# A change to a kernel

A Trainium2 kernel in raw Bass. Each change is traced through the code before it is run; then its result is given, and at the end why.

## The kernel

This version passes the check below. Parts that the changes do not touch are left out, as marked.

~~~python
from contextlib import ExitStack
import numpy as np
import concourse.bass as bass
from concourse import mybir
F32 = mybir.dt.float32
F16 = mybir.dt.float16
BF16 = mybir.dt.bfloat16
I32 = mybir.dt.int32
U32 = mybir.dt.uint32
ALU = mybir.AluOpType
ACT = mybir.ActivationFunctionType
AX = mybir.AxisListType
P = 128
EPS = 1e-5
def at_least(eng, sem, count):
    if isinstance(count, int) and count <= 0:
        return
    eng.wait_ge(sem, count)
def lm_tower(nc, x, table, proj, Wq, bq, Wk, bk, Wv, bv, Wg, bg, We, be, W1, b1, W2, b2, Wp, bp, gamma, beta, out):
    B, S = x.shape
    VOCAB, RANK = table.shape
    D = proj.shape[0]
    G, E = We.shape[0], We.shape[2]
    H = W1.shape[3]
    NT = B * S // P
    TOKENS = NT * P
    CB = S // P
    DR = D - P
    D1 = D + 1
    EX = G * E
    K = 2
    HC = H // P
    C = 1 + G
    SLOTS = 4
# ... lines 35 to 41 stand in the diff
    x_rows = nc.dram_tensor("x_rows", [TOKENS, ROW], F32).ap()
    y_rows = nc.dram_tensor("y_rows", [K * TOKENS + SLOTS * P, D], F32).ap()
    with ExitStack() as ctx:
        def sb(name, shape, dt=F32):
            return ctx.enter_context(nc.sbuf_tensor(name, shape, dt))
        def sem(name):
            return ctx.enter_context(nc.semaphore(name))
        diff = sb("diff", [P, P])
        ident = sb("ident", [P, P])
        before = sb("before", [P, P], BF16)
# ... lines 52 to 62 stand in the diff
        qkv = sb("qkv", [D // 2, 3, 2, D1])
        AT_m = sb("AT_m", [P, D1])
        AT_r = sb("AT_r", [DR + 1, D1])
        WvT_m = sb("WvT_m", [P, D])
        WvT_r = sb("WvT_r", [DR + 1, D])
        gate_m = sb("gate_m", [P, C, 4])
        gate_r = sb("gate_r", [DR, C, 4])
        gate_b = sb("gate_b", [P, C, 4])
# ... lines 71 to 86 left out
        gram_r = sb("gram_r", [DR + 1, 2, D1])
# ... lines 88 to 96 left out
        ve = sb("ve", [P, 3, CB])
        sd = sb("sd", [P, 3, CB])
# ... lines 99 to 109 stand in the diff
        second = sb("second", [P, NT, G])
        gmax2 = sb("gmax2", [P, NT])
        sel = sb("sel", [P, K, NT, EX])
        both = sb("both", [P, NT, EX], BF16)
        wg_ = sb("wg_", [P, NT, G])
# ... lines 115 to 127 stand in the diff
        placed = sb("placed", [P, K, NT, EX])
        slot_f = sb("slot_f", [P, K * NT])
# ... lines 130 to 138 stand in the diff
        dest_i = [sb(f"dest_i{u}", [P, 1], I32) for u in range(SLOTS)]
        xg = [sb(f"xg{u}", [P, ROW]) for u in range(SLOTS)]
# ... lines 141 to 147 left out
        ys = sb("ys", [P, K, NT, D])
        room = ys[:, 0, :, :].rearrange("p i d -> p (i d)").bitcast(F16)
        hot_lane = room[:, 0:K * NT * P].rearrange("p (m l) -> p m l", l=P)
        hot_tile = room[:, K * NT * P:K * NT * (P + ST)].rearrange("p (m t) -> p m t", t=ST)
# ... lines 152 to 158 stand in the diff
        pY = [ctx.enter_context(nc.psum_tensor(f"pY{u}", [P, 512], F32)) for u in range(2)]
        ps_low = pA[0][:, 0:P]
        ps_lg = pA[0][:, P:P + NT * C * 4]
# ... lines 162 to 165 left out
        ps_gm, ps_gr = pX[0][:, 0:D1], pX[0][0:DR + 1, D1:2 * D1]
        ps_vm, ps_vr = pX[1][:, 0:D], pX[1][0:DR + 1, D:2 * D]
        ps_bm, ps_br = pY[0][:, 0:D], pY[0][0:DR + 1, D:2 * D]
        ps_o = pY[1][:, 0:CB * D].rearrange("p (c d) -> p c d", c=CB)
        ps_am, ps_ar = pX[0][:, 0:D1], pX[0][0:DR + 1, D1:2 * D1]
        ps_wm, ps_wr = pX[1][:, 0:D], pX[1][0:DR + 1, D:2 * D]
        ps_pr = pY[0][:, 0:D]
        ps_2m, ps_2r = pY[0][:, D:D + EX], pY[0][0:DR, D + EX:D + 2 * EX]
        ps_2p = pY[1][0:EX, 0:D]
# ... lines 175 to 180 stand in the diff
        proj_in, qkv_in, gate_in, tail_in, b2_in, b2p_in = (sem(n) for n in (
            "proj_in", "qkv_in", "gate_in", "tail_in", "b2_in", "b2p_in"))
        consts, idle_set = sem("consts"), sem("idle_set")
        dve_done = sem("dve_done")
        masks = sem("masks")
        setup_mm, setup_ev = sem("setup_mm"), sem("setup_ev")
        low_mm, low_ev = sem("low_mm"), sem("low_ev")
        h_mm, h_ev, h_norm = sem("h_mm"), sem("h_ev"), sem("h_norm")
        var1, sd1, var2, sd2 = (sem(n) for n in ("var1", "sd1", "var2", "sd2"))
        xT_mm, xT_ev = sem("xT_mm"), sem("xT_ev")
        gram_mm, gram_ev = sem("gram_mm"), sem("gram_ev")
        gv_mm, gv_ev = sem("gv_mm"), sem("gv_ev")
        bb_mm, bb_ev = sem("bb_mm"), sem("bb_ev")
        att_mm, h2_done, x2_done = sem("att_mm"), sem("h2_done"), sem("x2_done")
        x2_out = sem("x2_out")
        x2T_mm, x2T_ev = sem("x2T_mm"), sem("x2T_ev")
        logits = sem("logits")
        lg_ready, lg_exp = sem("lg_ready"), sem("lg_exp")
        picked, counted = sem("picked"), sem("counted")
        hot, hot_t, inv_mm, routed, pool_done, slots_known, ends_known, experts_known, proj_twice = (sem(n) for n in (
            "hot", "hot_t", "inv_mm", "routed", "pool_done", "slots_known", "ends_known", "experts_known", "proj_twice"))
        resid = sem("resid")
        token_copied, dest_copied, pool_passed = sem("token_copied"), sem("dest_copied"), sem("pool_passed")
        tok_in = [sem(f"tok_in{u}") for u in range(SLOTS)]
        w_in = [sem(f"w_in{u}") for u in range(SLOTS)]
        sent = [sem(f"sent{u}") for u in range(SLOTS)]
        xs_mm, xs_ev, up_mm, gelu_done, down_mm, y_ev = (sem(n) for n in (
            "xs_mm", "xs_ev", "up_mm", "gelu_done", "down_mm", "y_ev"))
        moe_done = sem("moe_done")
        ys_in = [sem(f"ys_in{b}") for b in range(B)]
        y1w, mix_done, mixT_mm, mixT_ev, proj_mm, fin_done, fin_out = (sem(n) for n in (
            "y1w", "mix_done", "mixT_mm", "mixT_ev", "proj_mm", "fin_done", "fin_out"))
        var3, sd3, root_step, norm3, z_done, gam_done = (sem(n) for n in (
# ... lines 214 to 223 left out
        def tiles_in_use(eng):
            eng.wait_ge(experts_known, 1)
# ... lines 226 to 228 left out
        def _(sp):
            with nc.allow_non_contiguous_dma(reason="small weights and ids"):
# ... lines 231 to 233 left out
                for n, (w, b) in enumerate(((Wv, bv), (Wk, bk), (Wq, bq))):
                    sp.dma_start(qkv[:, n, :, 0:D], w.rearrange("(p a) d -> p a d", a=2)).then_inc(qkv_in, 16)
                    sp.dma_start(qkv[:, n, :, D:D1], b.rearrange("(p a o) -> p a o", a=2, o=1)).then_inc(qkv_in, 16)
                we = We.rearrange("g d e -> d g e")
                sp.dma_start(gate_m[:, 0, :], Wg[0:P, :]).then_inc(gate_in, 16)
                sp.dma_start(gate_r[:, 0, :], Wg[P:D, :]).then_inc(gate_in, 16)
                sp.dma_start(gate_m[:, 1:C, :], we[0:P]).then_inc(gate_in, 16)
                sp.dma_start(gate_r[:, 1:C, :], we[P:D]).then_inc(gate_in, 16)
                sp.dma_start(gate_b[:, 0, :], bg.partition_broadcast(P)).then_inc(gate_in, 16)
                sp.dma_start(gate_b[:, 1:C, :], be.partition_broadcast(P)).then_inc(gate_in, 16)
# ... lines 244 to 252 left out
            sp.wait_ge(setup_ev, 4)
            sp.dma_start(Wp_r[DR:DR + EX, :], b2p[:, :]).then_inc(b2p_in, 16)
            sp.wait_ge(experts_known, 1)
# ... lines 256 to 282 left out
            for b in range(B):
                sp.wait_ge(fin_done, b + 1)
                sp.dma_start(out_b[b], fin[:, CB * b:CB * b + CB, :]).then_inc(fin_out, 16)
            sp.wait_ge(fin_out, 16 * B)
        @block.gpsimd
        def _(pool):
            iota = dict(allow_small_or_imprecise_dtypes=True)
            pool.iota(diff[:, :], [[1, P]], base=0, channel_multiplier=-1, **iota).then_inc(consts, 1)
            pool.wait_ge(ids_in, 16)
            for i in range(NT):
                pool.indirect_dma_start(emb[:, i, :], None, table, bass.IndirectOffsetOnAxis(
# ... lines 294 to 330 stand in the diff
                pool.wait_ge(token_copied, t + 1)
                pool.sem_inc(pool_passed, 1)
                pool.indirect_dma_start(xg[u][:, :], None, x_rows, bass.IndirectOffsetOnAxis(
                    ap=token_i[u][:, :].bitcast(U32), axis=0)).then_inc(tok_in[u], 16)
# ... lines 335 to 340 stand in the diff
                at_least(pool, sent[u], 16 * i)
                pool.tensor_copy(dest_i[u][:, :], dest_of[:, bass.ds(t, 1)]).then_inc(dest_copied, 1)
# ... lines 343 to 361 left out
            for b in range(B):
                tiles = slice(CB * b, CB * b + CB)
                pool.wait_ge(gam_done, b + 1)
                pool.tensor_tensor(fin[:, tiles, :], fin[:, tiles, :], h2[:, tiles, :], ALU.add).then_inc(fin_done, 1)
        @block.scalar
        def _(act):
            def copy(dst, src, s=None):
# ... lines 369 to 385 stand in the diff
                    act.wait_ge(low_mm, b + 1)
                    at_least(act, h_mm, b - 1)
                    copy(lowT[:, b % 2, :], ps_low, low_ev)
                if stage(s, 1):
                    b = s - 1
                    act.wait_ge(gv_mm, b + 1)
# ... lines 392 to 397 stand in the diff
                    for c in range(CB):
                        copy(h[:, CB * b + c, :], ps_h[c], h_ev)
                if stage(s, 2):
                    b = s - 2
                    act.wait_ge(x2T_mm, b + 1)
# ... lines 403 to 411 stand in the diff
                    at_least(act, att_mm, b - 1)
                    copy(bb_m[:, b % 2, :], ps_bm)
                    copy(bb_r[:, b % 2, :], ps_br, bb_ev)
                if stage(s, 0):
# ... lines 416 to 418 left out
                    copy(gram_m[:, b % 2, :], ps_gm)
                    copy(gram_r[:, b % 2, :], ps_gr, gram_ev)
                    act.wait_ge(xT_mm, b + 1)
# ... lines 422 to 441 stand in the diff
                at_least(act, down_mm, t - 1)
                nc.scalar.activation(hT[v][:, :], pA[v][:, 0:H], ACT.Gelu).then_inc(gelu_done, 1)
# ... lines 444 to 448 left out
            used = tiles_in_use(act)
            with act.Fori(FULL, ROUNDS) as i:
# ... lines 451 to 457 stand in the diff
            def turned_mix(j):
                act.wait_ge(mixT_mm, j + 1)
                at_least(act, proj_mm, j - 1)
                copy(mixT_m[:, j % 2, :], pX[j % 2][:, 0:P])
                copy(mixT_r[:, j % 2, :], pX[j % 2][0:DR + EX + 1, P:2 * P], mixT_ev)
# ... lines 463 to 470 left out
            for b in range(B):
                act.wait_ge(var3, b + 1)
                nc.scalar.activation(sd[:, 2, :], ve[:, 2, :], ACT.Sqrt).then_inc(sd3, 1)
# ... lines 474 to 479 left out
                for c in range(CB):
                    nc.scalar.activation(fin[:, CB * b + c, :], ps_y[b % 3][c], ACT.Identity, bias=nm[:, c:c + 1],
                                         scale=rs[:, 2, c:c + 1]).then_inc(z_done, 1)
# ... lines 483 to 485 left out
        def _(dve):
            made = [0]
            def link(ins):
                made[0] += 1
                ins.then_inc(dve_done, 1)
                dve.wait_ge(dve_done, made[0])
# ... lines 492 to 494 left out
            nc.vector.memset(idle[:, :], 1.0).then_inc(idle_set, 1)
            nc.vector.memset(x2[:, :, D:ROW], 1.0)
            nc.vector.memset(mixw[:, :, D + EX:D + EX + 1], 1.0)
            link(nc.vector.memset(xh[:, :, :, D:D1], 1.0))
            nc.vector.memset(carry[:, :, 0:1], 0.0)
            dve.wait_ge(consts, 1)
# ... lines 501 to 520 stand in the diff
                    for c in range(CB):
                        dve.wait_ge(h_ev, CB * b + c + 1)
                        ins = nc.vector.bn_stats(stats[:, 0, c, :], h[:, CB * b + c, :])
                    link(ins)
# ... lines 525 to 527 left out
                    at_least(dve, xT_mm, b - 1)
                    for c in range(CB):
# ... lines 530 to 535 stand in the diff
                    dve.wait_ge(att_mm, b + 1)
                    nc.vector.tensor_tensor(h2[:, tiles, :], ps_o, h[:, tiles, :], ALU.add).then_inc(h2_done, 1)
                    dve.wait_ge(h2_done, b + 1)
                    for c in range(CB):
                        ins = nc.vector.bn_stats(stats[:, 1, c, :], h2[:, CB * b + c, :])
                    link(ins)
                    for c in range(CB):
                        ins = nc.vector.bn_aggr(mv[:, 1, c, :], stats[:, 1, c, :])
                    link(ins)
                    rsqrt(1, var2, sd2, b + 1)
                    for c in range(CB):
# ... lines 547 to 605 stand in the diff
                                 place[:, :, :].unsqueeze(1).to_broadcast([P, K, NT, EX]), ALU.mult))
            link(V.tensor_reduce(slot_f[:, :], placed[:, :, :, :].rearrange("p k i e -> p (k i) e"), AX.X, ALU.add))
            link(V.tensor_copy(slot_i[:, :], slot_f[:, :]))
            V.tensor_scalar(slot_t[:, 0, :], slot_i[:, :], 7, None, ALU.arith_shift_right)
            link(V.tensor_scalar(slot_t[:, 1, :], slot_i[:, :], P - 1, None, ALU.bitwise_and))
# ... lines 611 to 638 stand in the diff
            link(V.tensor_copy(wsel[:, :, :], sel[:, 0, :, :]))
            link(V.tensor_tensor(mixw[:, :, D:D + EX], placed[:, 0, :, :], placed[:, 1, :, :], ALU.add))
            def turned(t, v):
                dve.wait_ge(xs_mm, t + 1)
                at_least(dve, up_mm, t - 1)
                V.tensor_copy(xs_m[v][:, :], pX[v][:, 0:P])
                V.tensor_copy(xs_r[v][:, :], pX[v][0:DR + 1, P:2 * P]).then_inc(xs_ev, 1)
            turned(0, 0)
            turned(1, 1)
            def body(t, u, i):
# ... lines 649 to 652 left out
                V.tensor_copy(yo[u][:, :], pY[v][:, 0:D]).then_inc(y_ev, 1)
# ... lines 654 to 664 left out
            def times_gamma(b):
                dve.wait_ge(z_done, CB * b + CB)
                tiles = slice(CB * b, CB * b + CB)
                V.tensor_tensor(fin[:, tiles, :], fin[:, tiles, :], gam[:, :].unsqueeze(1).to_broadcast([P, CB, D]),
                                ALU.mult).then_inc(gam_done, 1)
            def mix(i):
                dve.wait_ge(y1w, i + 1)
                V.scalar_tensor_tensor(out=mixw[:, i, 0:D], in0=ys[:, 1, i, :], scalar=wk[:, 1, i:i + 1],
                                       in1=ys[:, 0, i, :], op0=ALU.mult, op1=ALU.add).then_inc(mix_done, 1)
            for i in range(2 * CB):
                mix(i)
            for b in range(B):
                for c in range(CB):
                    dve.wait_ge(proj_mm, CB * b + c + 1)
                    ins = V.bn_stats(stats[:, 0, c, :], ps_y[b % 3][c])
                link(ins)
                for c in range(CB):
                    ins = V.bn_aggr(mv[:, 2, c, :], stats[:, 0, c, :])
# ... lines 683 to 687 left out
                V.reciprocal(rs[:, 2, :], sd[:, 2, :]).then_inc(root_step, 1)
# ... lines 689 to 695 left out
                V.reciprocal(rs[:, 2, :], tn[:, 2, :]).then_inc(root_step, 1)
                dve.wait_ge(root_step, 3 * b + 3)
                V.scalar_tensor_tensor(out=nm[:, :], in0=mv[:, 2, :, 0], scalar=-1.0, in1=rs[:, 2, :],
                                       op0=ALU.mult, op1=ALU.mult).then_inc(norm3, 1)
            times_gamma(B - 1)
        @block.tensor
        def _(pe):
            def two(out_ap, m_l, m_r, r_l, r_r):
                pe.matmul(out_ap, m_l, r_l, start=True, stop=False)
                return pe.matmul(out_ap, m_r, r_r, start=False, stop=True)
            pe.wait_ge(masks, 2)
            half = ident[0:D // 2, 0:D // 2]
            pe.wait_ge(proj_twice, 1)
            for a in range(2):
# ... lines 710 to 722 stand in the diff
                    pe.wait_ge(gathered[b], 16 * CB)
                    at_least(pe, low_ev, b)
                    pe.transpose(ps_low, emb[:, CB * b:CB * b + CB, :].rearrange("p c r -> p (c r)"),
                                 ident[:, :]).then_inc(low_mm, 1)
                if stage(s, 1):
# ... lines 728 to 731 left out
                    two(ps_vm, gram_m[:, q, 0:P], gram_r[:, q, 0:P], WvT_m[:, :], WvT_r[:, :])
                    two(ps_vr, gram_m[:, q, P:D1], gram_r[:, q, P:D1], WvT_m[:, :], WvT_r[:, :]).then_inc(gv_mm, 1)
# ... lines 734 to 741 left out
                if stage(s, 2):
                    b = s - 2
                    pe.wait_ge(x2_done, b + 1)
                    pe.wait_ge(xT_ev, min(b + 2, B))
                    for c in range(CB):
                        pe.transpose(ps_x2m[:, c * P:(c + 1) * P], x2[:, CB * b + c, 0:P], ident[:, :])
                        mm = pe.transpose(ps_x2r[:, c * P:(c + 1) * P], x2[:, CB * b + c, P:D], ident[:, :])
                    mm.then_inc(x2T_mm, 1)
                if stage(s, 1):
# ... lines 751 to 754 left out
                    two(ps_bm, AT_m[:, 0:P], AT_r[:, 0:P], gv_m[:, q, :], gv_r[:, q, :])
                    two(ps_br, AT_m[:, P:D1], AT_r[:, P:D1], gv_m[:, q, :], gv_r[:, q, :]).then_inc(bb_mm, 1)
                if stage(s, 2):
                    b = s - 2
# ... lines 759 to 764 stand in the diff
                                 x2T_r[:, b % 2, c * P:(c + 1) * P],
                                 gate_m[:, :, :].rearrange("p c e -> p (c e)"), gate_r[:, :, :].rearrange("p c e -> p (c e)"))
                    mm.then_inc(logits, 1)
                if stage(s, 1):
# ... lines 769 to 773 left out
                    for c in range(CB):
                        mm = two(ps_o[:, c, :], xT_m[:, q, c * P:(c + 1) * P], xT_r[:, q, c * P:(c + 1) * P],
                                 bb_m[:, q, :], bb_r[:, q, :])
# ... lines 777 to 782 stand in the diff
                    for rows, lo, hi in ((ps_gm, 0, P), (ps_gr, P, D1)):
                        for c in range(CB):
                            mm = pe.matmul(rows, xh[:, q, c, lo:hi], xh[:, q, c, :], start=(c == 0), stop=(c == CB - 1))
                    mm.then_inc(gram_mm, 1)
                    at_least(pe, x2T_ev, b - 1)
                    for c in range(CB):
                        pe.transpose(ps_xm[:, c * P:(c + 1) * P], xh[:, q, c, 0:P], ident[:, :])
                        mm = pe.transpose(ps_xr[:, c * P:(c + 1) * P], xh[:, q, c, P:D1], ident[:, :])
                    mm.then_inc(xT_mm, 1)
            pe.wait_ge(b2_in, 48)
            pe.wait_ge(bb_ev, B)
            pe.transpose(ps_2m, b2_s[:, 0:P], ident[0:EX, 0:EX])
            pe.transpose(ps_2r, b2_s[:, P:D], ident[0:EX, 0:EX]).then_inc(setup_mm, 1)
            pe.wait_ge(setup_ev, 3)
            pe.wait_ge(h2_done, B)
            two(ps_2p, b2T_m[:, :], b2T_r[:, :], Wp_m[:, :], Wp_r[0:DR, :]).then_inc(setup_mm, 1)
            pe.wait_ge(picked, 1)
# ... lines 800 to 808 stand in the diff
            mm.then_inc(inv_mm, 1)
            def turn(t, u, loads):
                v = u % 2
                pe.wait_ge(tok_in[u], loads)
                at_least(pe, xs_ev, t - 1)
                pe.transpose(pX[v][:, 0:P], xg[u][:, 0:P], ident[:, :])
                pe.transpose(pX[v][0:DR + 1, P:2 * P], xg[u][:, P:D1], ident[:, :]).then_inc(xs_mm, 1)
            def up(t, u, loads):
                v = u % 2
                pe.wait_ge(xs_ev, t + 1)
                pe.wait_ge(w_in[u], loads)
                at_least(pe, gelu_done, t - 1)
                for j in range(HC):
                    mm = two(pA[v][:, j * P:(j + 1) * P], W1_m[u][:, j::HC], W1_r[u][:, j::HC], xs_m[v][:, :], xs_r[v][:, :])
                mm.then_inc(up_mm, 1)
            def down(t, u):
# ... lines 825 to 827 left out
                for j in range(HC):
                    mm = pe.matmul(pY[v][:, 0:D], hT[v][:, j * P:(j + 1) * P], W2_s[u][:, j, :],
# ... lines 830 to 837 stand in the diff
                down(t, u)
            for u in range(SLOTS):
# ... lines 840 to 844 left out
            with pe.Fori(FULL, ROUNDS) as i:
# ... lines 846 to 848 left out
            for i in range(NT + 1):
                if i < NT:
# ... lines 851 to 853 left out
                    pe.transpose(pX[i % 2][0:DR + EX + 1, P:2 * P], mixw[:, i, P:D + EX + 1], ident[:, :]).then_inc(mixT_mm, 1)
                if i >= 1:
# ... lines 856 to 861 left out
                    two(ps_y[j // CB % 3][j % CB], mixT_m[:, j % 2, :], mixT_r[:, j % 2, :], Wp_m[:, :], Wp_r[:, :]).then_inc(proj_mm, 1)
# ... lines 863 to 879 left out
~~~

## The check

Each version is built for the chip and then run in the instruction-level simulator with its race detector on. The run must end, and the outputs must be finite and agree with the reference within bounds. A version can fail by a data race, a semaphore race, a deadlock, NaN or inf, wrong values, a read of memory that it has not written, or a refusal by the build. The simulator fills memory that was never written with NaN and refuses most reads of bytes that still belong to an earlier tile.

## Change 1, to the kernel above

~~~diff
--- before.py
+++ after.py
@@ -35,7 +35,8 @@
     ROUNDS = -(-(K * TOKENS // P + EX - 1) // SLOTS)
     ST = ROUNDS * SLOTS
     STP = ST + 2 * SLOTS
-    OWN = 24
+    OWN = 20
+    EARLY = (B - 2) * CB
     FULL = K * TOKENS // P // SLOTS
     assert (CB, RANK, K) == (2, 64, 2) and HC * P == H and S == CB * P
     ROW = 200
@@ -52,11 +53,10 @@
         ones = sb("ones", [P, P], BF16)
         lane = sb("lane", [P, P], F16)
         rank4 = sb("rank4", [P, G])
-        step128 = sb("step128", [P, NT])
-        tile_no = sb("tile_no", [P, STP])
+        tile_no = sb("tile_no", [P, 1])
         carry = sb("carry", [P, EX, NT])
         row_id = sb("row_id", [P, K, NT])
-        dump = sb("dump", [P, STP // SLOTS, SLOTS])
+        dump = sb("dump", [P, ROUNDS, SLOTS])
         ids = sb("ids", [P, NT], I32)
         proj_s = sb("proj_s", [D // 2, 2, 2, RANK])
         projT = sb("projT", [P, D])
@@ -99,11 +99,15 @@
         rs = sb("rs", [P, 3, CB])
         tn = sb("tn", [P, 3, CB])
         lg = sb("lg", [P, NT * C, 4])
+        lg_read, experts_counted, experts_mm, tokens_known = (sem(n) for n in (
+            "lg_read", "experts_counted", "experts_mm", "tokens_known"))
         lx = sb("lx", [P, NT * C, 4])
         r4 = sb("r4", [P, NT * C])
         pr = sb("pr", [P, NT, C, 4])
         pmax = sb("pmax", [P, NT, C])
         first = sb("first", [P, NT, C, 4])
+        pr_v, first_v = (a[:, :, :, :].rearrange("p i c e -> p (i c) e") for a in (pr, first))
+        pmax_v = pmax[:, :, :].rearrange("p i c -> p (i c)")
         key = sb("key", [P, NT * C, 4])
         kmax = sb("kmax", [P, NT * C])
         pg2 = sb("pg2", [P, NT, G])
@@ -115,13 +119,13 @@
         wk = sb("wk", [P, K, NT])
         total = sb("total", [P, EX, NT])
         upto = sb("upto", [P, EX, NT])
-        more = sb("more", [P, EX, NT])
+        count_i = sb("count_i", [P, 2, EX], I32)
         tiles_e = sb("tiles_e", [P, EX])
         end_e = sb("end_e", [P, EX])
         unit = sb("unit", [P, EX])
         base_e = sb("base_e", [P, EX])
-        past = sb("past", [1, STP, EX])
-        expert_f = sb("expert_f", [1, STP])
+        past = sb("past", [P, EX])
+        expert_f = sb("expert_f", [P, 1])
         expert = sb("expert", [1, STP], I32)
         tiles_used = sb("tiles_used", [1, 1], I32)
         place = sb("place", [P, NT, EX])
@@ -130,9 +134,9 @@
         slot_i = sb("slot_i", [P, K * NT], I32)
         slot_t = sb("slot_t", [P, 2, K * NT], I32)
         slot_p = sb("slot_p", [P, 2, K * NT])
-        inv = sb("inv", [P, 6, STP])
+        inv = sb("inv", [P, 4, ST])
         token_of = sb("token_of", [P, STP], I32)
-        dest_of = sb("dest_of", [P, STP], I32)
+        dest_of = sb("dest_of", [P, ST], I32)
         mixw = sb("mixw", [P, NT, D + EX + 1])
         wsel = sb("wsel", [P, NT, EX])
         token_i = [sb(f"token_i{u}", [P, 1], I32) for u in range(SLOTS)]
@@ -152,7 +156,7 @@
         mixT_m = sb("mixT_m", [P, 2, P])
         mixT_r = sb("mixT_r", [DR + EX + 1, 2, P])
         nm = sb("nm", [P, CB])
-        idle = sb("idle", [P, 1])
+        idle = sb("idle", [P, 8])
         fin = h
         pA = [ctx.enter_context(nc.psum_tensor(f"pA{u}", [P, 1024], F32)) for u in range(2)]
         pX = [ctx.enter_context(nc.psum_tensor(f"pX{u}", [P, 512], F32)) for u in range(2)]
@@ -175,6 +179,8 @@
         ps_rank = pX[0][:, 0:NT * EX].rearrange("p (i e) -> p i e", e=EX)
         ps_tot = pX[1][:, 0:NT * EX].rearrange("p (i e) -> p i e", e=EX)
         ps_inv = pY[0][:, 0:ST]
+        ps_expert_row = pY[1][0:1, 0:P]
+        ps_experts = pY[1][0:1, 0:STP]
         ps_y = [[pY[c][:, 0:D] for c in range(CB)]] + [[pA[u][:, 512 * c:512 * c + D] for c in range(CB)] for u in range(2)]
         ids_in = sem("ids_in")
         gathered = [sem(f"gathered{b}") for b in range(B)]
@@ -294,37 +300,34 @@
                     ap=ids[:, i:i + 1].bitcast(U32), axis=0)).then_inc(gathered[i // CB], 16)
             pool.iota(lane[:, :], [[1, P]], base=0, channel_multiplier=0, **iota).then_inc(consts, 1)
             pool.iota(rank4[:, :], [[-1, G]], base=G, channel_multiplier=0, **iota).then_inc(consts, 1)
-            pool.iota(step128[:, :], [[P, NT]], base=0, channel_multiplier=0, **iota).then_inc(consts, 1)
-            pool.iota(tile_no[:, :], [[1, STP]], base=0, channel_multiplier=0, **iota).then_inc(consts, 1)
+            pool.iota(tile_no[:, :], [[0, 1]], base=0, channel_multiplier=1, **iota).then_inc(consts, 1)
             pool.iota(row_id[:, 0, :], [[1, NT]], base=1, channel_multiplier=NT, **iota).then_inc(consts, 1)
             pool.iota(row_id[:, 1, :], [[-1, NT]], base=-1, channel_multiplier=-NT, **iota).then_inc(consts, 1)
-            pool.iota(dump[:, :, :], [[0, STP // SLOTS], [P, SLOTS]], base=K * TOKENS, channel_multiplier=1, **iota).then_inc(consts, 1)
-            pool.memset(inv[:, 0, ST:STP], 0.0).then_inc(consts, 1)
+            pool.iota(dump[:, :, :], [[0, ROUNDS], [P, SLOTS]], base=K * TOKENS, channel_multiplier=1, **iota).then_inc(consts, 1)
+            pool.memset(token_of[:, ST:STP], 0).then_inc(consts, 1)
             pool.wait_ge(tail_in, 48)
             pool.wait_ge(x2_done, B)
             pool.tensor_tensor(h2[:, :, :], h2[:, :, :], bet[:, :].unsqueeze(1).to_broadcast([P, NT, D]),
                                ALU.add).then_inc(resid, 1)
             pool.wait_ge(ends_known, 1)
-            pool.tensor_tensor(past[:, :, :], tile_no[0:1, :].unsqueeze(2).to_broadcast([1, STP, EX]),
-                               end_e[0:1, :].unsqueeze(1).to_broadcast([1, STP, EX]), ALU.subtract).then_inc(pool_done, 1)
+            pool.tensor_tensor(past[:, :], tile_no[:, :].to_broadcast([P, EX]), end_e[:, :], ALU.subtract).then_inc(pool_done, 1)
             pool.wait_ge(pool_done, 1)
-            pool.tensor_scalar(past[:, :, :], past[:, :, :], 0.0, None, ALU.is_ge).then_inc(pool_done, 1)
+            pool.tensor_scalar(past[:, :], past[:, :], 0.0, None, ALU.is_ge).then_inc(pool_done, 1)
             pool.wait_ge(pool_done, 2)
             width, steps = EX // 2, 2
             while width:
-                into = past[:, :, 0:width] if width > 1 else expert_f[:, :].unsqueeze(2)
-                pool.tensor_tensor(into, past[:, :, 0:width], past[:, :, width:2 * width], ALU.add).then_inc(pool_done, 1)
+                into = past[:, 0:width] if width > 1 else expert_f[:, :]
+                pool.tensor_tensor(into, past[:, 0:width], past[:, width:2 * width], ALU.add).then_inc(pool_done, 1)
                 steps += 1
                 pool.wait_ge(pool_done, steps)
                 width //= 2
-            pool.tensor_scalar(expert[:, :], expert_f[:, :], float(EX - 1), None, ALU.min)
-            pool.tensor_copy(tiles_used[:, :], end_e[0:1, EX - 1:EX]).then_inc(experts_known, 1)
+            pool.tensor_scalar(expert_f[:, :], expert_f[:, :], float(EX - 1), None, ALU.min).then_inc(experts_counted, 1)
             pool.wait_ge(slots_known, 1)
             rows = row_id[:, :, :].rearrange("p k i -> p (k i)")
             for m in range(OWN, K * NT):
                 pool.tensor_scalar(hot_tile[:, m, :], lane[:, 0:ST], slot_p[:, 0, m:m + 1], rows[:, m:m + 1],
                                    ALU.is_equal, ALU.mult).then_inc(hot_t, 1)
-            pool.wait_ge(routed, 1)
+            pool.wait_ge(tokens_known, 1)
             pool.wait_ge(x2_out, 16 * B)
             def gather(t, u):
                 pool.tensor_copy(token_i[u][:, :], token_of[:, bass.ds(t, 1)]).then_inc(token_copied, 1)
@@ -335,6 +338,7 @@
             for t in range(SLOTS + 1):
                 at_least(pool, xs_mm, t - SLOTS + 1)
                 gather(t, t % SLOTS)
+            pool.wait_ge(routed, 1)
             def body(t, u, i):
                 pool.wait_ge(xs_mm, t + 2)
                 gather(t + SLOTS + 1, (u + 1) % SLOTS)
@@ -369,17 +373,27 @@
                 ins = nc.scalar.activation(dst, src, ACT.Copy)
                 if s is not None:
                     ins.then_inc(s, 1)
+            loads = [0]
+            def load_table(function):
+                loads[0] += 1
+                nc.scalar.activation(idle[:, loads[0]:loads[0] + 1], idle[:, 0:1], function)
+            def exponentials(lo, hi):
+                act.wait_ge(lg_ready, 1 if lo == 0 else 2)
+                nc.scalar.activation(lg[:, C * lo:C * hi, :], lx[:, C * lo:C * hi, :], ACT.Exp).then_inc(lg_exp, 1)
             def halves(rows):
                 return rows.rearrange("q (p a) -> q a p", a=2)
             def turned(rows):
                 return rows.rearrange("q (a p) -> q a p", a=2)
             act.wait_ge(setup_mm, 1)
             copy(halves(projT[:, :]), turned(ps_pr), setup_ev)
-            act.wait_ge(setup_mm, 2)
-            copy(halves(WvT_m[:, :]), turned(ps_wm))
-            copy(halves(WvT_r[:, :]), turned(ps_wr))
-            nc.scalar.activation(AT_m[:, :], ps_am, ACT.Copy, scale=float(D) ** -0.5)
-            nc.scalar.activation(AT_r[:, :], ps_ar, ACT.Copy, scale=float(D) ** -0.5).then_inc(setup_ev, 1)
+            act.wait_ge(idle_set, 1)
+            load_table(ACT.Sqrt)
+            def attention_weights():
+                act.wait_ge(setup_mm, 2)
+                copy(halves(WvT_m[:, :]), turned(ps_wm))
+                copy(halves(WvT_r[:, :]), turned(ps_wr))
+                nc.scalar.activation(AT_m[:, :], ps_am, ACT.Copy, scale=float(D) ** -0.5)
+                nc.scalar.activation(AT_r[:, :], ps_ar, ACT.Copy, scale=float(D) ** -0.5).then_inc(setup_ev, 1)
             for s in range(STEPS):
                 if stage(s, 0):
                     b = s
@@ -392,6 +406,8 @@
                     at_least(act, bb_mm, b - 1)
                     copy(gv_m[:, b % 2, :], ps_vm)
                     copy(gv_r[:, b % 2, :], ps_vr, gv_ev)
+                if s >= B:
+                    load_table(ACT.Exp)
                 if stage(s, 0):
                     b = s
                     act.wait_ge(h_mm, b + 1)
@@ -403,9 +419,13 @@
                     at_least(act, logits, b - 1)
                     copy(x2T_m[:, b % 2, :], ps_x2m)
                     copy(x2T_r[:, b % 2, :], ps_x2r, x2T_ev)
+                if s == B:
+                    exponentials(0, EARLY)
                 if stage(s, 0):
                     act.wait_ge(var1, s + 1)
                     nc.scalar.activation(sd[:, 0, :], ve[:, 0, :], ACT.Sqrt).then_inc(sd1, 1)
+                if s == 0:
+                    attention_weights()
                 if stage(s, 1):
                     b = s - 1
                     act.wait_ge(bb_mm, b + 1)
@@ -422,20 +442,22 @@
                     at_least(act, att_mm, b - 1)
                     copy(xT_m[:, b % 2, :], ps_xm)
                     copy(xT_r[:, b % 2, :], ps_xr, xT_ev)
+                if s == B:
+                    load_table(ACT.Sqrt)
                 if stage(s, 1):
                     b = s - 1
                     act.wait_ge(var2, b + 1)
                     nc.scalar.activation(sd[:, 1, :], ve[:, 1, :], ACT.Sqrt).then_inc(sd2, 1)
-            act.wait_ge(idle_set, 1)
-            nc.scalar.activation(idle[:, :], idle[:, :], ACT.Exp)
             act.wait_ge(setup_mm, 3)
             copy(b2T_m[:, :], ps_2m)
             copy(b2T_r[:, :], ps_2r, setup_ev)
+            exponentials(EARLY, NT)
+            load_table(ACT.Gelu)
             act.wait_ge(setup_mm, 4)
             copy(b2p[:, :], ps_2p, setup_ev)
-            act.wait_ge(lg_ready, 1)
-            nc.scalar.activation(lg[:, :, :], lx[:, :, :], ACT.Exp).then_inc(lg_exp, 1)
-            nc.scalar.activation(idle[:, :], idle[:, :], ACT.Gelu)
+            act.wait_ge(experts_mm, 1)
+            copy(expert[:, :], ps_experts)
+            copy(tiles_used[:, :], end_e[0:1, EX - 1:EX], experts_known)
             def body(t, u):
                 v = u % 2
                 act.wait_ge(up_mm, t + 1)
@@ -451,7 +473,7 @@
                 for u in range(SLOTS):
                     with act.If(used > i * SLOTS + u):
                         body(i * SLOTS + u, u)
-            nc.scalar.activation(idle[:, :], idle[:, :], ACT.Sqrt)
+            load_table(ACT.Sqrt)
             def scaled(i):
                 act.wait_ge(ys_in[i // CB], 16)
                 nc.scalar.activation(ys[:, 0, i, :], ys[:, 0, i, :], ACT.Copy, scale=wk[:, 0, i:i + 1]).then_inc(y1w, 1)
@@ -501,20 +523,53 @@
             nc.vector.tensor_scalar(ident[:, :], diff[:, :], 0.0, None, ALU.is_equal).then_inc(masks, 1)
             dve.wait_ge(proj_in, 16)
             nc.vector.tensor_copy(proj_s[:, :, 1, :], proj_s[:, :, 0, :]).then_inc(proj_twice, 1)
-            nc.vector.tensor_scalar(before[:, :], diff[:, :], 0.0, None, ALU.is_gt).then_inc(masks, 1)
+            nc.vector.tensor_scalar(before[:, :], diff[:, :], 0.0, -1.0, ALU.is_gt, ALU.add).then_inc(masks, 1)
             def root_input(n, ready):
                 nc.vector.tensor_scalar(ve[:, n, :], mv[:, n, :, 1], EPS, 0.25, ALU.add, ALU.mult).then_inc(ready, 1)
             def newton(n):
-                for c in range(CB):
-                    ins = nc.vector.tensor_scalar(tn[:, n, c:c + 1], rs[:, n, c:c + 1], ve[:, n, c:c + 1],
-                                                  sd[:, n, c:c + 1], ALU.mult, ALU.add)
-                return ins
+                link(nc.vector.tensor_tensor(tn[:, n, :], rs[:, n, :], ve[:, n, :], ALU.mult))
+                return nc.vector.tensor_tensor(tn[:, n, :], tn[:, n, :], sd[:, n, :], ALU.add)
             def rsqrt(n, ready, root, count):
                 root_input(n, ready)
                 dve.wait_ge(root, count)
                 link(nc.vector.reciprocal(rs[:, n, :], sd[:, n, :]))
                 link(newton(n))
                 link(nc.vector.reciprocal(rs[:, n, :], tn[:, n, :]))
+            V = nc.vector
+            def probabilities(lo, hi, n):
+                rows = slice(C * lo, C * hi)
+                N = C * (hi - lo)
+                lg_v = lg[:, rows, :].rearrange("p (i c) e -> p i (c e)", c=C)
+                dve.wait_ge(logits, hi // CB)
+                V.tensor_tensor(lg_v, ps_lg[:, 4 * C * lo:4 * C * hi].rearrange("p (i n) -> p i n", n=4 * C),
+                                gate_b[:, :, :].rearrange("p c e -> p (c e)").unsqueeze(1).to_broadcast([P, hi - lo, 4 * C]),
+                                ALU.add).then_inc(lg_read, 1)
+                dve.wait_ge(lg_read, n)
+                link(V.tensor_reduce(r4[:, rows], lg[:, rows, :], AX.X, ALU.max))
+                V.tensor_tensor(lx[:, rows, :], lg[:, rows, :], r4[:, rows].unsqueeze(2).to_broadcast([P, N, 4]),
+                                ALU.subtract).then_inc(lg_ready, 1)
+                dve.wait_ge(lg_exp, n)
+                link(V.tensor_reduce(r4[:, rows], lg[:, rows, :], AX.X, ALU.add))
+                link(V.reciprocal(r4[:, rows], r4[:, rows]))
+                link(V.tensor_tensor(pr_v[:, rows, :], lg[:, rows, :], r4[:, rows].unsqueeze(2).to_broadcast([P, N, 4]),
+                                     ALU.mult))
+            def top(chosen, best, prob, n, keys, kbest):
+                link(V.tensor_reduce(best, prob, AX.X, ALU.max))
+                link(V.tensor_tensor(chosen, prob, best.unsqueeze(2).to_broadcast([P, n, 4]), ALU.is_equal))
+                link(V.tensor_tensor(keys, chosen, rank4[:, :].unsqueeze(1).to_broadcast([P, n, 4]), ALU.mult))
+                link(V.tensor_reduce(kbest, keys, AX.X, ALU.max))
+                return V.tensor_tensor(chosen, keys, kbest.unsqueeze(2).to_broadcast([P, n, 4]), ALU.is_equal)
+            def pick(lo, hi):
+                rows, tiles, n = slice(C * lo, C * hi), slice(lo, hi), hi - lo
+                link(top(first_v[:, rows, :], pmax_v[:, rows], pr_v[:, rows, :], C * n, key[:, rows, :], kmax[:, rows]))
+                link(V.scalar_tensor_tensor(out=pg2[:, tiles, :], in0=first[:, tiles, 0, :], scalar=-4.0,
+                                            in1=pr[:, tiles, 0, :], op0=ALU.mult, op1=ALU.add))
+                link(top(second[:, tiles, :], gmax2[:, tiles], pg2[:, tiles, :], n, key[:, 0:n, :], kmax[:, 0:n]))
+                for k, group in enumerate((first[:, tiles, 0, :], second[:, tiles, :])):
+                    ins = V.tensor_tensor(sel[:, k, tiles, :].rearrange("p i (g e) -> p i g e", g=G),
+                                          group.unsqueeze(3).to_broadcast([P, n, G, E]), first[:, tiles, 1:C, :], ALU.mult)
+                link(ins)
+                return V.tensor_tensor(both[:, tiles, :], sel[:, 0, tiles, :], sel[:, 1, tiles, :], ALU.add)
             for s in range(STEPS):
                 if stage(s, 0):
                     b = s
@@ -530,6 +585,10 @@
                         ins = nc.vector.tensor_scalar(xh[:, b % 2, c, 0:D], h[:, CB * b + c, :], mv[:, 0, c, 0:1],
                                                       rs[:, 0, c:c + 1], ALU.subtract, ALU.mult)
                     ins.then_inc(h_norm, 1)
+                if s == B:
+                    dve.wait_ge(gate_in, 96)
+                    dve.wait_ge(consts, 8)
+                    probabilities(0, EARLY, 1)
                 if stage(s, 1):
                     b = s - 1
                     tiles = slice(CB * b, CB * b + CB)
@@ -547,59 +606,21 @@
                         ins = nc.vector.tensor_scalar(x2[:, CB * b + c, 0:D], h2[:, CB * b + c, :], mv[:, 1, c, 0:1],
                                                       rs[:, 1, c:c + 1], ALU.subtract, ALU.mult)
                     ins.then_inc(x2_done, 1)
-            V = nc.vector
-            dve.wait_ge(logits, B)
-            dve.wait_ge(gate_in, 96)
-            dve.wait_ge(consts, 9)
-            N = NT * C
-            lg_v = lg[:, :, :].rearrange("p (i c) e -> p i (c e)", c=C)
-            link(V.tensor_tensor(lg_v, ps_lg.rearrange("p (i n) -> p i n", i=NT),
-                                 gate_b[:, :, :].rearrange("p c e -> p (c e)").unsqueeze(1).to_broadcast([P, NT, 4 * C]),
-                                 ALU.add))
-            link(V.tensor_reduce(r4[:, :], lg[:, :, :], AX.X, ALU.max))
-            V.tensor_tensor(lx[:, :, :], lg[:, :, :], r4[:, :].unsqueeze(2).to_broadcast([P, N, 4]),
-                            ALU.subtract).then_inc(lg_ready, 1)
-            dve.wait_ge(lg_exp, 1)
-            link(V.tensor_reduce(r4[:, :], lg[:, :, :], AX.X, ALU.add))
-            link(V.reciprocal(r4[:, :], r4[:, :]))
-            pr_v = pr[:, :, :, :].rearrange("p i c e -> p (i c) e")
-            link(V.tensor_tensor(pr_v, lg[:, :, :], r4[:, :].unsqueeze(2).to_broadcast([P, N, 4]), ALU.mult))
-            def top(chosen, best, prob, n, keys, kbest):
-                link(V.tensor_reduce(best, prob, AX.X, ALU.max))
-                link(V.tensor_tensor(chosen, prob, best.unsqueeze(2).to_broadcast([P, n, 4]), ALU.is_equal))
-                link(V.tensor_tensor(keys, chosen, rank4[:, :].unsqueeze(1).to_broadcast([P, n, 4]), ALU.mult))
-                link(V.tensor_reduce(kbest, keys, AX.X, ALU.max))
-                link(V.tensor_tensor(chosen, keys, kbest.unsqueeze(2).to_broadcast([P, n, 4]), ALU.is_equal))
-            top(first[:, :, :, :].rearrange("p i c e -> p (i c) e"), pmax[:, :, :].rearrange("p i c -> p (i c)"),
-                pr_v, N, key[:, :, :], kmax[:, :])
-            link(V.scalar_tensor_tensor(out=pg2[:, :, :], in0=first[:, :, 0, :], scalar=-4.0, in1=pr[:, :, 0, :],
-                                        op0=ALU.mult, op1=ALU.add))
-            top(second[:, :, :], gmax2[:, :], pg2[:, :, :], NT, key[:, 0:NT, :], kmax[:, 0:NT])
-            groups = (first[:, :, 0, :], second[:, :, :])
-            gws = (pmax[:, :, 0], gmax2[:, :])
-            for k in range(K):
-                ins = V.tensor_tensor(sel[:, k, :, :].rearrange("p i (g e) -> p i g e", g=G),
-                                      groups[k].unsqueeze(3).to_broadcast([P, NT, G, E]),
-                                      first[:, :, 1:C, :], ALU.mult)
-            link(ins)
-            V.tensor_tensor(both[:, :, :], sel[:, 0, :, :], sel[:, 1, :, :], ALU.add).then_inc(picked, 1)
-            for k in range(K):
-                link(V.tensor_tensor(wg_[:, :, :], groups[k], pmax[:, :, 1:C], ALU.mult))
-                link(V.tensor_reduce(wk[:, k, :], wg_[:, :, :], AX.X, ALU.add))
-                link(V.tensor_tensor(wk[:, k, :], wk[:, k, :], gws[k], ALU.mult))
+            pick(0, EARLY)
+            probabilities(EARLY, NT, 2)
+            pick(EARLY, NT).then_inc(picked, 1)
             dve.wait_ge(counted, 1)
             link(V.tensor_copy(total[:, :, :], ps_tot.rearrange("p i e -> p e i")))
             link(V.tensor_tensor_scan(upto[:, :, :].rearrange("p e i -> p (e i)"),
                                       carry[:, :, :].rearrange("p e i -> p (e i)"),
                                       total[:, :, :].rearrange("p e i -> p (e i)"), 0.0, ALU.mult, ALU.add))
-            link(V.tensor_tensor(more[:, :, :], upto[:, :, NT - 1:NT].to_broadcast([P, EX, NT]),
-                                 step128[:, :].unsqueeze(1).to_broadcast([P, EX, NT]), ALU.is_gt))
-            link(V.tensor_reduce(tiles_e[:, :], more[:, :, :], AX.X, ALU.add))
+            link(V.tensor_scalar(count_i[:, 0, :], upto[:, :, NT - 1], float(P - 1), None, ALU.add))
+            link(V.tensor_scalar(count_i[:, 1, :], count_i[:, 0, :], 7, None, ALU.arith_shift_right))
+            link(V.tensor_copy(tiles_e[:, :], count_i[:, 1, :]))
             link(V.tensor_tensor_scan(end_e[:, :], unit[:, :], tiles_e[:, :], 0.0, ALU.mult, ALU.add))
             link(V.tensor_tensor(base_e[:, :], end_e[:, :], tiles_e[:, :], ALU.subtract))
             V.tensor_scalar(base_e[:, :], base_e[:, :], float(P), None, ALU.mult).then_inc(ends_known, 1)
             dve.wait_ge(ends_known, 1)
-            link(V.tensor_tensor(upto[:, :, :], upto[:, :, :], total[:, :, :], ALU.subtract))
             link(V.tensor_tensor(upto[:, :, :], upto[:, :, :], base_e[:, :].unsqueeze(2).to_broadcast([P, EX, NT]), ALU.add))
             link(V.tensor_tensor(place[:, :, :], ps_rank, upto[:, :, :].rearrange("p e i -> p i e"), ALU.add))
             link(V.tensor_tensor(placed[:, :, :, :], sel[:, :, :, :],
@@ -611,28 +632,31 @@
             V.tensor_copy(slot_p[:, :, :], slot_t[:, :, :]).then_inc(slots_known, 1)
             dve.wait_ge(slots_known, 1)
             rows = row_id[:, :, :].rearrange("p k i -> p (k i)")
-            for q in range(0, K * NT, 8):
-                ms = slice(q, q + 8)
+            for q in range(0, K * NT, OWN // 2):
+                ms = slice(q, min(q + OWN // 2, K * NT))
                 if q < OWN:
-                    link(V.tensor_tensor(hot_tile[:, ms, :], lane[:, 0:ST].unsqueeze(1).to_broadcast([P, 8, ST]),
-                                         slot_p[:, 0, ms].unsqueeze(2).to_broadcast([P, 8, ST]), ALU.is_equal))
+                    link(V.tensor_tensor(hot_tile[:, ms, :], lane[:, 0:ST].unsqueeze(1).to_broadcast([P, OWN // 2, ST]),
+                                         slot_p[:, 0, ms].unsqueeze(2).to_broadcast([P, OWN // 2, ST]), ALU.is_equal))
                     V.tensor_tensor(hot_tile[:, ms, :], hot_tile[:, ms, :],
-                                    rows[:, ms].unsqueeze(2).to_broadcast([P, 8, ST]), ALU.mult)
-                for m in range(q, q + 8):
+                                    rows[:, ms].unsqueeze(2).to_broadcast([P, OWN // 2, ST]), ALU.mult)
+                for m in range(ms.start, ms.stop):
                     V.tensor_scalar(hot_lane[:, m, :], lane[:, :], slot_p[:, 1, m:m + 1], None, ALU.is_equal).then_inc(hot, 1)
             dve.wait_ge(inv_mm, 1)
-            link(V.tensor_copy(inv[:, 0, 0:ST], ps_inv))
-            V.tensor_scalar(inv[:, 1, :], inv[:, 0, :], 0.0, float(TOKENS), ALU.is_lt, ALU.mult)
-            link(V.tensor_scalar(inv[:, 2, :], inv[:, 0, :], -1.0, None, ALU.mult))
-            link(V.tensor_tensor(inv[:, 2, :], inv[:, 2, :], inv[:, 0, :], ALU.max))
-            V.tensor_scalar(inv[:, 3, :], inv[:, 2, :], 0.5, None, ALU.is_gt)
-            link(V.tensor_scalar(inv[:, 2, :], inv[:, 2, :], -1.0, 0.0, ALU.add, ALU.max))
-            V.tensor_copy(token_of[:, :], inv[:, 2, :])
-            link(V.tensor_tensor(inv[:, 4, :], inv[:, 2, :], inv[:, 1, :], ALU.add))
+            V.tensor_scalar(inv[:, 0, :], ps_inv, 0.0, float(TOKENS), ALU.is_lt, ALU.mult)
+            link(V.tensor_scalar(inv[:, 1, :], ps_inv, -1.0, None, ALU.mult))
+            link(V.tensor_tensor(inv[:, 1, :], inv[:, 1, :], ps_inv, ALU.max))
+            V.tensor_scalar(token_of[:, 0:ST], inv[:, 1, :], -1.0, 0.0, ALU.add, ALU.max).then_inc(tokens_known, 1)
+            V.tensor_scalar(inv[:, 2, :], inv[:, 1, :], 0.5, None, ALU.is_gt)
+            link(V.tensor_tensor(inv[:, 3, :], inv[:, 1, :], inv[:, 0, :], ALU.add))
             spare = dump[:, :, :].rearrange("p a b -> p (a b)")
-            link(V.tensor_tensor(inv[:, 5, :], inv[:, 4, :], spare, ALU.subtract))
-            link(V.tensor_tensor(inv[:, 5, :], inv[:, 5, :], inv[:, 3, :], ALU.mult))
-            V.tensor_tensor(dest_of[:, :], inv[:, 5, :], spare, ALU.add).then_inc(routed, 1)
+            link(V.scalar_tensor_tensor(out=inv[:, 3, :], in0=inv[:, 3, :], scalar=-1.0, in1=spare,
+                                        op0=ALU.add, op1=ALU.subtract))
+            link(V.tensor_tensor(inv[:, 3, :], inv[:, 3, :], inv[:, 2, :], ALU.mult))
+            V.tensor_tensor(dest_of[:, :], inv[:, 3, :], spare, ALU.add).then_inc(routed, 1)
+            for k, (group, gw) in enumerate(((first[:, :, 0, :], pmax[:, :, 0]), (second[:, :, :], gmax2[:, :]))):
+                link(V.tensor_tensor(wg_[:, :, :], group, pmax[:, :, 1:C], ALU.mult))
+                link(V.tensor_reduce(wk[:, k, :], wg_[:, :, :], AX.X, ALU.add))
+                link(V.tensor_tensor(wk[:, k, :], wk[:, k, :], gw, ALU.mult))
             for k in range(K):
                 V.tensor_tensor(placed[:, k, :, :], sel[:, k, :, :],
                                 wk[:, k, :].unsqueeze(2).to_broadcast([P, NT, EX]), ALU.mult)
@@ -710,13 +734,14 @@
                 mm = pe.transpose(ps_pr[:, a * D // 2:(a + 1) * D // 2],
                                   proj_s[:, a, :, :].rearrange("p c r -> p (c r)"), half)
             mm.then_inc(setup_mm, 1)
-            pe.wait_ge(qkv_in, 16 * 6)
-            for a in range(2):
-                pe.transpose(ps_wm[:, a * D // 2:(a + 1) * D // 2], qkv[:, 0, a, 0:P], half)
-                pe.transpose(ps_wr[:, a * D // 2:(a + 1) * D // 2], qkv[:, 0, a, P:D1], half)
-            two(ps_am, qkv[:, 1, 0, 0:P], qkv[:, 1, 1, 0:P], qkv[:, 2, 0, :], qkv[:, 2, 1, :])
-            two(ps_ar, qkv[:, 1, 0, P:D1], qkv[:, 1, 1, P:D1], qkv[:, 2, 0, :], qkv[:, 2, 1, :]).then_inc(setup_mm, 1)
-            pe.wait_ge(setup_ev, 2)
+            pe.wait_ge(setup_ev, 1)
+            def attention_weights():
+                pe.wait_ge(qkv_in, 16 * 6)
+                for a in range(2):
+                    pe.transpose(ps_wm[:, a * D // 2:(a + 1) * D // 2], qkv[:, 0, a, 0:P], half)
+                    pe.transpose(ps_wr[:, a * D // 2:(a + 1) * D // 2], qkv[:, 0, a, P:D1], half)
+                two(ps_am, qkv[:, 1, 0, 0:P], qkv[:, 1, 1, 0:P], qkv[:, 2, 0, :], qkv[:, 2, 1, :])
+                two(ps_ar, qkv[:, 1, 0, P:D1], qkv[:, 1, 1, P:D1], qkv[:, 2, 0, :], qkv[:, 2, 1, :]).then_inc(setup_mm, 1)
             for s in range(STEPS):
                 if stage(s, 0):
                     b = s
@@ -759,6 +784,8 @@
                     if b == 0:
                         pe.wait_ge(gate_in, 96)
                     pe.wait_ge(x2T_ev, b + 1)
+                    if b == EARLY // CB:
+                        pe.wait_ge(lg_read, 1)
                     for c in range(CB):
                         i = CB * b + c
                         mm = two(ps_lg[:, i * 4 * C:(i + 1) * 4 * C], x2T_m[:, b % 2, c * P:(c + 1) * P],
@@ -777,6 +804,9 @@
                     mm.then_inc(att_mm, 1)
                 if stage(s, 0):
                     b = s
+                    if s == 0:
+                        attention_weights()
+                        pe.wait_ge(setup_ev, 2)
                     q = b % 2
                     pe.wait_ge(h_norm, b + 1)
                     at_least(pe, gram_ev, b)
@@ -800,9 +830,10 @@
             chosen = both[:, :, :].rearrange("p i e -> p (i e)")
             pe.matmul(ps_rank.rearrange("p i e -> p (i e)"), before[:, :], chosen, start=True, stop=True)
             pe.matmul(ps_tot.rearrange("p i e -> p (i e)"), ones[:, :], chosen, start=True, stop=True).then_inc(counted, 1)
+            pe.wait_ge(setup_ev, 4)
+            pe.wait_ge(experts_counted, 1)
+            pe.transpose(ps_expert_row, expert_f[:, :], ident[:, :]).then_inc(experts_mm, 1)
             for m in range(K * NT):
-                if m == 0:
-                    pe.wait_ge(setup_ev, 4)
                 pe.wait_ge(hot, m + 1)
                 at_least(pe, hot_t, m + 1 - OWN)
                 mm = pe.matmul(ps_inv, hot_lane[:, m, :], hot_tile[:, m, :], start=(m == 0), stop=(m == K * NT - 1))
@@ -830,8 +861,8 @@
                                    start=(j == 0), stop=(j == HC - 1))
                 mm.then_inc(down_mm, 1)
             turn(0, 0, 16)
+            up(0, 0, 64)
             turn(1, 1, 16)
-            up(0, 0, 64)
             def body(t, u, i):
                 turn(t + 2, (u + 2) % SLOTS, 16 * (i + (2 if u >= SLOTS - 2 else 1)))
                 up(t + 1, (u + 1) % SLOTS, 64 * (i + (2 if u == SLOTS - 1 else 1)))
~~~

### Trace

1. Hunks in order.
 - Constants: OWN 24 to 20, new EARLY=(B-2)*CB.
 - Buffers: tile_no becomes [P,1], past [P,EX], expert_f [P,1], dump and dest_of ST columns, inv [P,4,ST], idle [P,8]; count_i is new, step128 and more are gone. New semaphores: lg_read, experts_counted, experts_mm, tokens_known. New PSUM views: ps_expert_row and ps_experts in pY[1].
 - Pool: iotas, memset of token_of's tail, experts counted on partitions, gathers after tokens_known, routed waited later.
 - Act: load_table, exponentials in two parts, attention_weights moved into step 0, expert and tiles_used copied here.
 - DVE: `before` shifted by -1, newton in two ops, probabilities/pick in two parts, tile counts by shift, hot loop in tens, shorter inv chain, wk later.
 - PE: attention_weights moved, lg_read wait, expert transpose, up(0) before turn(1).

2. Sizes. The old loop `range(0, K * NT, 8)` with OWN=24 suits K*NT=32: NT=16, B=8, CB=2. This is inferred, since x's shape is not printed. With C=5 and EX=16, ROUNDS=ceil(47/4)=12, ST=48, STP=56, EARLY=12. Space falls: past and tile_no lose whole rows, idle gains 28 bytes.

3. Does consts reach 8? Increments: diff, lane, rank4, tile_no, two row_id, dump, token_of memset. That is eight, all from Pool in order; `dve.wait_ge(consts, 8)` matches.

4. Attention weights. PE now passes setup_ev 1, does low(0) and h(0), then writes pX[0] and pX[1] and waits `setup_ev, 2` before the gram writes pX[0]. Act at s=0 does low, h, the var1 root, then waits setup_mm 2. Could var1 depend on the weights? It comes from h_ev through DVE statistics, so no cycle. AT and WvT are first read by PE after setup_ev 2. The order of setup_ev increments (1 proj, 2 weights, 3 b2T, 4 b2p) is kept.

5. The early softmax, s=B=8. DVE waits `logits, hi // CB` = 6, so batches 0..5; PE issued logits(5) at s=7. Act at s=8 copies gv(7), loads Exp, copies x2T(6), waits lg_ready 1. x2T(6) needs x2_done 7, from DVE at s=7, and xT_ev 8, from Act at s=7. DVE reads ps_lg, increments lg_read, then lg_ready; Act exponentiates; DVE continues at lg_exp 1. PE at logits(6): `if b == EARLY // CB` is 6==6, waits lg_read 1. No loop of waits: of the logits increments, lg_read needs only 6.

6. Is that PSUM read safe? pA[0] bank 0 holds ps_low (128 columns) and ps_lg (320), to column 448. low(7) was issued by PE and copied by Act in s=7 before x2T_ev allowed logits(5), so it precedes logits 6. logits(6) is gated by lg_read. The lines placing ps_h, ps_x2m, ps_xm are left out, but 256-column views cannot fit in the 64 columns left. The Trainium skill asks for guarding by bank and quadrant; the lg_read wait does so.

7. End of the loop. Act at s=9 copies x2T(7), then waits setup_mm 3, copies b2T, then exponentials(12,16) wait lg_ready 2. PE needs logits(7), in its own s=9, and setup_ev 3; DVE needs logits 8, lg_read 2. All are reachable. b2p follows, setup_ev 4. load_table indices: 1 Sqrt, 2 Exp, 3 Sqrt, 4 Exp, 5 Gelu, 6 Sqrt if STEPS is B+2; within 8. Column 0 is never overwritten, and idle_set is waited first.

8. pick's slices. First call: key rows 0:60, then key[:,0:12]; second: rows 60:80, then key[:,0:4]. Each op of top is linked, the last by the caller, so key's reuse is ordered. The first `both` add is unlinked; DVE is strict FIFO and `picked` sits on the later add, over disjoint tiles. Shapes: group.unsqueeze(3) gives [P,n,G,1], against first[:,tiles,1:C,:] [P,n,G,4]. Legal.

9. Sign of `before`. Now (j>p)-1, that is -1 where p>=j. ps_rank[j] is minus the number of chosen rows p>=j. Does place still fit? upto is inclusive of the tile, so upto plus ps_rank is the earlier tiles plus rows p<j. The removed `upto - total` is exactly accounted for. -1 is exact in bf16.

10. Tile counts: (count+127)>>7 equals the old number of 128*i below count; counts are exact in fp32 and int32. Every partition has the totals, through `ones`, so end_e is valid on all 128.

11. Experts. tile_no is the partition number; past[p,e]=(p-end_e>=0); halving 8,4,2,1 sums into expert_f with pool_done waits 3..6; min EX-1. PE waits setup_ev 4 (ps_2p in pY[1] read) and h2_done 8 (ps_o read), then transposes [128,1] to [1,128]. Act reads columns 0:56, all written. tiles_used reads end_e after a chain from ends_known. Is there a cycle? Act copies b2p before waiting experts_mm, so setup_ev 4 arrives. The next pY[1] write, down(1), needs gelu_done from Act, after its copy. An int32 output of an Act copy is the least familiar operand; the Trainium skill does not say whether it is refused, and nothing printed refuses it.

12. Hot loop: q=0,10,20,30; slices 0:10, 10:20, 20:30, 30:32. DVE makes hot_tile for 0..19, Pool for 20..31 (12 increments); PE's last wait is hot_t 12, hot 32. Both match.

13. inv chain. For r≠0: |r|-1+neg*TOKENS, the old value. For r=0 the product with inv[2]=0 leaves spare. `(inv3 + -1) - spare` follows op order. spare is [P,48], dest_of 48. All three ps_inv reads precede tokens_known on DVE, so a later down(0) into pY[0] is after them. token_of columns 48:56 are Pool's zeros; the furthest gather is 47+5=52. dest_of is read only at t<=47, and Pool waits routed before body.

14. wk moved after routed. Act's scaled reads it after ys_in; turned(0,0) on DVE comes after wk, and xs_ev leads through up, gelu, down, y_ev to that load. Closed for Act; DVE's own uses are linked.

15. up(0) before turn(1). up(0) needs xs_ev 1 (turned(0,0), xs_mm 1) and w_in[0]. Pool's fifth gather needs xs_mm 1. DVE's turned(1,1) waits xs_mm 2 but up does not need it. SP's weight loop is left out; its start is experts_known, given by Act before any of this.

16. newton: tn=rs*ve linked, then plus sd; same arithmetic, and each link carries its own count. The third caller is left out.

17. Weighing: no fault met. The riskiest new access is DVE's early read of ps_lg in a bank PE still writes; `pe.wait_ge(lg_read, 1)` closes it. Remaining doubt lies in unseen users of renamed buffers and the int32 copy on Act. The forecast is that the check passes.

Verdict before the run: it passes the check (chance of passing: 85 in 100).

### Result

The version passed the check.

## Why change 1 passed

A near version failed with a data race:

~~~text
RaceCondition: Single-core race (core 0)
READ(idle) without proper synchronization with prior op WRITE(idle) which is Activation instruction #120, but this READ is only synchronized with Activation instructions through #119.
Prior Instruction I-1402 : ACT Activation out=[dt.float32@idle_set:[[1, 128], [1, 1]]] in=[dt.float32@idle_set:[[1, 128], [1, 1]], 0, 1, 0] func=ActivationFunctionType.Exp 
Current Instruction I-1413 : ACT Activation out=[dt.float32@idle_set:[[1, 128], [1, 1]]] in=[dt.float32@idle_set:[[1, 128], [1, 1]], 0, 1, 0] func=ActivationFunctionType.Sqrt 
~~~

From that version to this one:

~~~diff
--- before.py
+++ after.py
@@ -157,5 +157,5 @@
         mixT_r = sb("mixT_r", [DR + EX + 1, 2, P])
         nm = sb("nm", [P, CB])
-        idle = sb("idle", [P, 1])
+        idle = sb("idle", [P, 8])
         fin = h
         pA = [ctx.enter_context(nc.psum_tensor(f"pA{u}", [P, 1024], F32)) for u in range(2)]
@@ -374,4 +374,8 @@
                 if s is not None:
                     ins.then_inc(s, 1)
+            loads = [0]
+            def load_table(function):
+                loads[0] += 1
+                nc.scalar.activation(idle[:, loads[0]:loads[0] + 1], idle[:, 0:1], function)
             def exponentials(lo, hi):
                 act.wait_ge(lg_ready, 1 if lo == 0 else 2)
@@ -384,5 +388,5 @@
             copy(halves(projT[:, :]), turned(ps_pr), setup_ev)
             act.wait_ge(idle_set, 1)
-            nc.scalar.activation(idle[:, :], idle[:, :], ACT.Sqrt)
+            load_table(ACT.Sqrt)
             def attention_weights():
                 act.wait_ge(setup_mm, 2)
@@ -404,5 +408,5 @@
                     copy(gv_r[:, b % 2, :], ps_vr, gv_ev)
                 if s >= B:
-                    nc.scalar.activation(idle[:, :], idle[:, :], ACT.Exp)
+                    load_table(ACT.Exp)
                 if stage(s, 0):
                     b = s
@@ -440,5 +444,5 @@
                     copy(xT_r[:, b % 2, :], ps_xr, xT_ev)
                 if s == B:
-                    nc.scalar.activation(idle[:, :], idle[:, :], ACT.Sqrt)
+                    load_table(ACT.Sqrt)
                 if stage(s, 1):
                     b = s - 1
@@ -449,5 +453,5 @@
             copy(b2T_r[:, :], ps_2r, setup_ev)
             exponentials(EARLY, NT)
-            nc.scalar.activation(idle[:, :], idle[:, :], ACT.Gelu)
+            load_table(ACT.Gelu)
             act.wait_ge(setup_mm, 4)
             copy(b2p[:, :], ps_2p, setup_ev)
@@ -470,5 +474,5 @@
                     with act.If(used > i * SLOTS + u):
                         body(i * SLOTS + u, u)
-            nc.scalar.activation(idle[:, :], idle[:, :], ACT.Sqrt)
+            load_table(ACT.Sqrt)
             def scaled(i):
                 act.wait_ge(ys_in[i // CB], 16)
~~~

The closest call is the ScalarE table load inside the last attention step. At `s == B` an Exp load and a Sqrt load follow each other with five waits between.

In the near version both ran in place on `idle[:, :]`, so the Sqrt read what the Exp wrote. The message says the read was synchronized only through #119, while the Exp is #120. By the printed Act order, #119 is likely the `gv_ev` copy just before the load. The waits between (`x2T_mm`, `logits`, `lg_ready`, `bb_mm`, `att_mm`) likely come from work that saw nothing later. PE's `x2T_ev` wait for `logits` is issued after `bb_mm`.

This version writes `idle[:, loads[0]:loads[0] + 1]` and reads `idle[:, 0:1]`. Column 0 is written by DVE's memset, ordered by `idle_set`, and no load writes it.

The old kernel also loaded in place. There `act.wait_ge(setup_mm, 4)` stood between Exp and Gelu, and PE reached that increment only after `setup_ev` 3, which Act raised after the Exp.

The rule comes from the message: order on one engine does not synchronize a read after a write. The VectorE page measures stale same-engine reads, one ScalarE case included. No chip run is shown.

The trace in hindsight. The forecast was right. Step 7 held the deciding fact, "Column 0 is never overwritten, and idle_set is waited first", but did not name the same-engine read after write that this avoids; step 17 put `ps_lg` first instead.

Step 6 is wrong in one number: it includes `ps_h` among "256-column views". `ps_h[c]` fills D columns of h, and D1 fits ROW = 200, so D is below 200; above 128, it still exceeds the 64 columns left.

Step 2's NT=16 is inferred; step 7's load count rests on an unseen STEPS; steps 11 and 14 lean on left-out lines of `down` and the ys load. The result settles, for the simulator, the int32 copy on Act and the unseen users of renamed buffers.

To carry over. When dummy activations that preload tables are moved or added, check whether each reads what an earlier one wrote, and whether a wait between them covers that very write; separate output columns and a never-rewritten input remove the need.
